# Reordering of the top-k, layernorm-statistics and candidate steps on the vector engine, and of the weighted sums and odd-tile scores on the tensor engine, within each pipelined round

A Trainium2 kernel in raw Bass, reviewed for correctness before it was run.

## The reference

~~~python
import numpy as np
import jax
import jax.numpy as jnp
def _softmax(x, axis=-1):
    return jax.nn.softmax(x, axis=axis)
def _gelu(x):
    return jax.nn.gelu(x, approximate=True)
def _silu(x):
    return jax.nn.silu(x)
def _sigmoid(x):
    return jax.nn.sigmoid(x)
def _layernorm(x, axis=-1, eps=1e-05):
    m = jnp.mean(x, axis=axis, keepdims=True)
    v = jnp.var(x, axis=axis, keepdims=True)
    return (x - m) / jnp.sqrt(v + eps)
def _scatter_add(tgt, idx, src, axis=0):
    return tgt.at[idx].add(src)
def _segment_sum(src, seg, n):
    return jax.ops.segment_sum(src, seg, n)
kernel_name = 'mk_xattn_ffn_d1_seqx_r4_b780c4'
def setup_inputs(seed: int=0):
    np.random.seed(seed)
    _w = jnp.asarray
    def _rec_inputs():
        import jax
        import jax.numpy as jnp
        _rk = jax.random.key(seed)
        x = 7.22e-05 + 1 * jax.random.normal(jax.random.fold_in(_rk, 1), (1, 2048, 256), jnp.float32)
        _lenS = 2048 - jax.random.randint(jax.random.fold_in(_rk, 7), (1,), 0, max(1, 2048 // 4) + 1, jnp.int32)
        _lenS2 = 1601 - jax.random.randint(jax.random.fold_in(_rk, 8), (1,), 0, max(1, 1601 // 4) + 1, jnp.int32)
        _ctx_1024P = jax.random.normal(jax.random.fold_in(_rk, 11), (1, 16, 256), jnp.float32)
        _ctx_1024c = jax.random.dirichlet(jax.random.fold_in(_rk, 511), 0.3 * jnp.ones((16,), jnp.float32), (1, 1601))
        _ctx_1024t = jnp.einsum('bsk,bkd->bsd', _ctx_1024c, _ctx_1024P)
        _ctx_1024t = _ctx_1024t * jax.lax.rsqrt(jnp.mean(jnp.square(_ctx_1024t)) + 1e-12) * 0.953939
        ctx_1024 = 2.81802e-05 + 1.00001 * (_ctx_1024t + 0.3 * jax.random.normal(jax.random.fold_in(_rk, 611), (1, 1601, 256), jnp.float32))
        return (x, ctx_1024)
    x, ctx_1024 = _rec_inputs()
    def _L0_xattn_setup():
        import jax, jax.numpy as jnp
        import numpy as np
        B, T, S, D = (4, 512, 1024, 256)
        TOP_K = 32
        def _read(query, mem_state, top_k, Wq, bq, Wk, bk, Wv, bv, Wo, bo):
            b, t, d = query.shape
            s = mem_state.shape[1]
            scale = 1.0 / np.sqrt(d)
            q = query @ Wq.T + bq
            k = mem_state @ Wk.T + bk
            v = mem_state @ Wv.T + bv
            scores = jnp.einsum('btd,bsd->bts', q, k) * scale
            if top_k < s:
                vals, idx = jax.lax.top_k(scores, top_k)
                b_ix = jnp.arange(b)[:, None, None]
                t_ix = jnp.arange(t)[None, :, None]
                masked = jnp.full_like(scores, -jnp.inf)
                scores = masked.at[b_ix, t_ix, idx].set(vals)
            attn = jax.nn.softmax(scores, axis=-1)
            ctx = jnp.einsum('bts,bsd->btd', attn, v)
            return ctx @ Wo.T + bo
        key = jax.random.key(seed)
        ks = jax.random.split(key, 12)
        std = 0.02
        inp = {'query': jax.random.normal(ks[0], (B, T, D), dtype=jnp.float32), 'mem_state': jax.random.normal(ks[1], (B, S, D), dtype=jnp.float32), 'top_k': TOP_K, 'Wq': jax.random.normal(ks[2], (D, D), dtype=jnp.float32) * std, 'bq': jnp.zeros((D,), dtype=jnp.float32), 'Wk': jax.random.normal(ks[3], (D, D), dtype=jnp.float32) * std, 'bk': jnp.zeros((D,), dtype=jnp.float32), 'Wv': jax.random.normal(ks[4], (D, D), dtype=jnp.float32) * std, 'bv': jnp.zeros((D,), dtype=jnp.float32), 'Wo': jax.random.normal(ks[5], (D, D), dtype=jnp.float32) * std, 'bo': jnp.zeros((D,), dtype=jnp.float32)}
        return inp
    _L0_xattn_all = _L0_xattn_setup()
    _L0_xattn_in = {k: v for k, v in _L0_xattn_all.items() if k in ('Wq', 'bq', 'Wk', 'bk', 'Wv', 'bv', 'Wo', 'bo')}
    del _L0_xattn_all
    def _L0_ffn_setup():
        import jax, jax.numpy as jnp
        import numpy as np
        EPS = 1e-05
        def rmsnorm(x):
            return x * jax.lax.rsqrt(jnp.mean(x * x, axis=-1, keepdims=True) + EPS)
        def act_quant(x):
            scale = 127.0 / jnp.clip(jnp.max(jnp.abs(x), axis=-1, keepdims=True), 1e-05)
            q = jnp.clip(jnp.round(x * scale), -128.0, 127.0) / scale
            return x + jax.lax.stop_gradient(q - x)
        def weight_quant(w):
            scale = 1.0 / jnp.clip(jnp.mean(jnp.abs(w)), 1e-05)
            q = jnp.clip(jnp.round(w * scale), -1.0, 1.0) / scale
            return w + jax.lax.stop_gradient(q - w)
        def bitlinear(x, w, b):
            xq = act_quant(rmsnorm(x))
            wq = weight_quant(w)
            return jnp.einsum('bsd,fd->bsf', xq, wq) + b
        key = jax.random.key(seed)
        k0, k1, k2 = jax.random.split(key, 3)
        B, S, D, F = (2, 2048, 256, 1024)
        x = jax.random.normal(k0, (B, S, D), dtype=jnp.float32)
        w1 = jax.random.normal(k1, (F, D), dtype=jnp.float32) * (1.0 / np.sqrt(D))
        b1 = jnp.zeros((F,), dtype=jnp.float32)
        w2 = jax.random.normal(k2, (D, F), dtype=jnp.float32) * (1.0 / np.sqrt(F))
        b2 = jnp.zeros((D,), dtype=jnp.float32)
        return {'x': x, 'w1': w1, 'b1': b1, 'w2': w2, 'b2': b2}
    _L0_ffn_all = _L0_ffn_setup()
    _L0_ffn_in = {k: v for k, v in _L0_ffn_all.items() if k in ('w1', 'b1', 'w2', 'b2')}
    del _L0_ffn_all
    return {'x': x, 'ctx_1024': ctx_1024, 'L0_xattn_Wq': _L0_xattn_in['Wq'], 'L0_xattn_bq': _L0_xattn_in['bq'], 'L0_xattn_Wk': _L0_xattn_in['Wk'], 'L0_xattn_bk': _L0_xattn_in['bk'], 'L0_xattn_Wv': _L0_xattn_in['Wv'], 'L0_xattn_bv': _L0_xattn_in['bv'], 'L0_xattn_Wo': _L0_xattn_in['Wo'], 'L0_xattn_bo': _L0_xattn_in['bo'], 'L0_ffn_w1': _L0_ffn_in['w1'], 'L0_ffn_b1': _L0_ffn_in['b1'], 'L0_ffn_w2': _L0_ffn_in['w2'], 'L0_ffn_b2': _L0_ffn_in['b2']}
def reference(x, ctx_1024, L0_xattn_Wq, L0_xattn_bq, L0_xattn_Wk, L0_xattn_bk, L0_xattn_Wv, L0_xattn_bv, L0_xattn_Wo, L0_xattn_bo, L0_ffn_w1, L0_ffn_b1, L0_ffn_w2, L0_ffn_b2):
    import jax
    import jax.numpy as jnp
    def _L0_xattn_ref(query, mem_state, top_k, Wq, bq, Wk, bk, Wv, bv, Wo, bo):
        import jax, jax.numpy as jnp
        import numpy as np
        B, T, S, D = (4, 512, 1024, 256)
        TOP_K = 32
        def _read(query, mem_state, top_k, Wq, bq, Wk, bk, Wv, bv, Wo, bo):
            b, t, d = query.shape
            s = mem_state.shape[1]
            scale = 1.0 / np.sqrt(d)
            q = query @ Wq.T + bq
            k = mem_state @ Wk.T + bk
            v = mem_state @ Wv.T + bv
            scores = jnp.einsum('btd,bsd->bts', q, k) * scale
            if top_k < s:
                vals, idx = jax.lax.top_k(scores, top_k)
                b_ix = jnp.arange(b)[:, None, None]
                t_ix = jnp.arange(t)[None, :, None]
                masked = jnp.full_like(scores, -jnp.inf)
                scores = masked.at[b_ix, t_ix, idx].set(vals)
            attn = jax.nn.softmax(scores, axis=-1)
            ctx = jnp.einsum('bts,bsd->btd', attn, v)
            return ctx @ Wo.T + bo
        return _read(query, mem_state, top_k, Wq, bq, Wk, bk, Wv, bv, Wo, bo)
    def _L0_ffn_ref(x, w1, b1, w2, b2):
        import jax, jax.numpy as jnp
        import numpy as np
        EPS = 1e-05
        def rmsnorm(x):
            return x * jax.lax.rsqrt(jnp.mean(x * x, axis=-1, keepdims=True) + EPS)
        def act_quant(x):
            scale = 127.0 / jnp.clip(jnp.max(jnp.abs(x), axis=-1, keepdims=True), 1e-05)
            q = jnp.clip(jnp.round(x * scale), -128.0, 127.0) / scale
            return x + jax.lax.stop_gradient(q - x)
        def weight_quant(w):
            scale = 1.0 / jnp.clip(jnp.mean(jnp.abs(w)), 1e-05)
            q = jnp.clip(jnp.round(w * scale), -1.0, 1.0) / scale
            return w + jax.lax.stop_gradient(q - w)
        def bitlinear(x, w, b):
            xq = act_quant(rmsnorm(x))
            wq = weight_quant(w)
            return jnp.einsum('bsd,fd->bsf', xq, wq) + b
        h = bitlinear(x, w1, b1)
        h = jax.nn.gelu(h, approximate=False)
        return bitlinear(h, w2, b2)
    x = x + _L0_xattn_ref(_layernorm(x, axis=-1), ctx_1024, 32, L0_xattn_Wq, L0_xattn_bq, L0_xattn_Wk, L0_xattn_bk, L0_xattn_Wv, L0_xattn_bv, L0_xattn_Wo, L0_xattn_bo)
    x = x + _L0_ffn_ref(_layernorm(x, axis=-1), L0_ffn_w1, L0_ffn_b1, L0_ffn_w2, L0_ffn_b2)
    return x
_drawn_inputs = setup_inputs
def setup_inputs(seed=0):
    import zlib
    import numpy as np
    out = dict(_drawn_inputs(seed))
    spreads = {'L0_xattn_bq': (0.0, 0.1),
     'L0_xattn_bk': (0.0, 0.1),
     'L0_xattn_bv': (0.0, 0.1),
     'L0_xattn_bo': (0.0, 0.1),
     'L0_ffn_b1': (0.0, 0.1),
     'L0_ffn_b2': (0.0, 0.1)}
    factors = {}
    for name, (base, spread) in spreads.items():
        noise = np.random.default_rng([zlib.crc32(name.encode()), seed]).standard_normal(out[name].shape)
        drawn = base * np.exp(spread * noise) if base else spread * noise
        out[name] = jnp.asarray(drawn.astype(out[name].dtype))
    for name, factor in factors.items():
        out[name] = (out[name] * factor).astype(out[name].dtype)
    return out
~~~

## The kernel before

This version passed the check below.

Parts that the change does not touch are left out, as marked.

~~~python
from contextlib import ExitStack
import numpy as np
import concourse.bass as bass
from concourse import mybir
F32 = mybir.dt.float32
BF16 = mybir.dt.bfloat16
ALU = mybir.AluOpType
ACT = mybir.ActivationFunctionType
AX = mybir.AxisListType
P = 128
D = 256
DC = D // P
T = 2048
S = 1601
F = 1024
FB = F // P
BANK = 512
TOPK = 32
ROUNDS = TOPK // 8
TILES = T // P
PAIRS = TILES // 2
SB = -(-S // P)
S_LAST = S - (SB - 1) * P
SC = -(-S // BANK)
CHUNKS = [(c * BANK, min(BANK, S - c * BANK)) for c in range(SC)]
QUADS = [(g, min(g + 4, SB)) for g in range(0, SB, 4)]
NT = len(QUADS)
DV = D + 1
SCALE = float(D) ** -0.5
EPS = 1e-5
LOWEST = -3.4028234e38
MAGIC = 12582912.0
PIECE = 50
PIECES = S // PIECE
CAND = 8 * PIECES
TURNS = 1 + 2 + NT + 4 + 1 + NT
RESULTS = 1 + 1 + 2 + 4
ROW1, ROW2, X2S = 7, 7, 5
LOOP = (2, PAIRS - 2)
LAST_ROUND = PAIRS + 2
class Count:
    def __init__(self, per_round):
        self.per_round, self.before, self.loop = per_round, 0, None
    def next(self):
        n = self.before
        self.before += 1
        return n if self.loop is None else (self.loop - LOOP[0]) * self.per_round + n
    def enter(self, register):
        self.loop, self.entry = register, self.before
    def leave(self):
        assert self.before == self.entry + self.per_round
        self.loop = None
        self.before = self.entry + self.per_round * (LOOP[1] - LOOP[0])
def rounds(engine, do_round, counts=()):
    for r in range(LOOP[0]):
# ... lines 56 to 64 left out
def build(nc, x, ctx, Wq, bq, Wk, bk, Wv, bv, Wo, bo, w1, b1, w2, b2, out):
# ... lines 66 to 68 left out
    with ExitStack() as stack:
        def sb(name, shape, dt=F32):
            return stack.enter_context(nc.sbuf_tensor(name, shape, dt))
        def sem(name):
            return stack.enter_context(nc.semaphore(name))
        score = [stack.enter_context(nc.psum_tensor(f"score{c}", [P, BANK], F32)) for c in range(SC)]
        turn = [stack.enter_context(nc.psum_tensor(f"turn{c}", [P, BANK], F32)) for c in range(2)]
        result = [stack.enter_context(nc.psum_tensor(f"result{c}", [P, BANK], F32)) for c in range(2)]
        prep = turn + result
        W4 = {n: sb(f"w_{n}", [P, DC, D]) for n in "qkvo"}
        WT = {n: sb(f"wt_{n}", [P, DC, D]) for n in "qko"}
# ... lines 80 to 154 left out
        e_ready, masked, p_ready = sem("e_ready"), sem("masked"), sem("p_ready")
        turned, turn_taken, xn_turned = sem("turned"), sem("turn_taken"), sem("xn_turned")
        result_ready, result_taken = sem("result_ready"), sem("result_taken")
        x2_step, xb_ready, bo_ready = sem("x2_step"), sem("xb_ready"), sem("bo_ready")
        row1_step, y1_ready, x2b_ready = sem("row1_step"), sem("y1_ready"), sem("x2b_ready")
# ... lines 160 to 162 left out
        JOB_WQK = 0
        JOB_CTX = JOB_WQK + 2
        NCTX = -(-SB // 2)
        JOB_K = JOB_CTX + NCTX
        JOB_MEAN = JOB_K + SC * DC
        JOB_Q0 = JOB_MEAN + 1
        JOB_WO = JOB_Q0 + 2
        JOB_WVO = JOB_WO + 1
        JOB_BVO = JOB_WVO + 1
        JOB_VO = JOB_BVO + 1
        JOB_W1 = JOB_VO + NCTX
        JOB_W2 = JOB_W1 + 4
        PREPS = JOB_W2 + 4
        PREPS_BVO = JOB_BVO + 1 - 2
        def taken_h(j, u):
            last = isinstance(j, int) and j == PAIRS - 1
            return j * RESULTS + (4 if last else 5) + 2 * u
        def taken_out(j, u):
# ... lines 181 to 231 left out
        def _(pool):
# ... lines 233 to 249 left out
            def normalise(j):
                wait_apart(pool, ln1_step, (j + 1) * 4)
                pool.tensor_scalar(ln1_r[:, 0, :], ln1_mv[:, :, 1], EPS, None, ALU.add).then_inc(ln1_row, 1)
                pool.wait_ge(ln1_row, j * 2 + 1)
                pool.tensor_tensor(ln1_r[:, 1, :], ln1_r[:, 0, :], minus_half[:, :], ALU.pow).then_inc(ln1_row, 1)
# ... lines 255 to 261 left out
            def row_scales_1(j):
# ... lines 263 to 275 left out
                step(pool.tensor_tensor(sc, inverse, r, ALU.mult))
                step(pool.tensor_scalar(dq, step_size, wmean[:, 0:1], None, ALU.mult))
            def quantise_1(j):
                for u in range(2):
# ... lines 280 to 291 left out
            def row_scales_2(j):
# ... lines 293 to 306 left out
                step(pool.tensor_tensor(sc, inverse, r, ALU.mult))
                step(pool.tensor_scalar(dq, step_size, wmean[:, 1:2], None, ALU.mult))
            normalise(0)
            pool.wait_ge(prep_ready, JOB_Q0 + 1)
# ... lines 311 to 335 left out
        def _(act):
# ... lines 337 to 346 left out
            for k, n in enumerate("kq"):
                taken(JOB_WQK + k, WT[n][:, :, :], bank(JOB_WQK + k)[:, :].rearrange("p (c o) -> p c o", c=DC))
            for k in range(NCTX):
                n = min(2 * P, S - 2 * k * P)
# ... lines 351 to 363 left out
            for c in range(SC):
                copy_scores(1, 1, c)
            taken(JOB_WO, WT["o"][:, :, :], bank(JOB_WO)[:, :].rearrange("p (c o) -> p c o", c=DC))
            taken(JOB_WVO, wvoT[:, :, :], bank(JOB_WVO)[:, :].rearrange("p (c o) -> p c o", c=DC))
            taken(JOB_BVO, bvo_bc[:, :], bank(JOB_BVO)[:, 0:D])
# ... lines 369 to 380 left out
            turns = Count(TURNS)
            def take_turn(dst, cols, parts=1, bias=None):
                k = turns.before % 2
                act.wait_ge(turned, turns.next() + 1)
                src = turn[k][0:dst.shape[0], 0:cols]
                if parts > 1:
                    src = src.rearrange("p (b n) -> p b n", b=parts)
                if bias is None:
                    act.activation(dst, src, ACT.Copy).then_inc(turn_taken, 1)
                else:
                    act.activation(dst, src, ACT.Identity, bias=bias).then_inc(turn_taken, 1)
            def take_weights(q):
                lo, hi = QUADS[q]
# ... lines 394 to 399 left out
            def do_round(r, stage):
# ... lines 401 to 432 left out
                if stage < PAIRS:
                    exp_all(r * 2 + 1, 1)
                    for q in range(NT):
                        take_weights(q)
                if stage >= 2:
# ... lines 438 to 442 left out
                        for h in range(2):
                            take_turn(y2T[:, h * 4:h * 4 + 4, u * P:(u + 1) * P], BANK, 4, unmagic_col[:, 0:1])
                if 1 <= stage <= PAIRS:
                    take_turn(y1T[:, :, :], 2 * D, DC, unmagic_col[:, 0:1])
            rounds(act, do_round, [turns])
        @block.vector
        def _(dve):
            def ln1_part_stats(j):
                dve.wait_ge(x_in_done, (j + 1) * 32)
                for u in range(2):
                    dve.bn_stats(ln1_part[:, u, :], x_in[:, u, :]).then_inc(ln1_step, 1)
            def ln1_stats(j):
                for u in range(2):
                    wait_apart(dve, ln1_step, j * 4 + u + 1)
                    dve.bn_aggr(ln1_mv[:, u, :], ln1_part[:, u, :]).then_inc(ln1_step, 1)
            def candidates(t, u, part=0, parts=1):
                if part == 0:
                    wait_apart(dve, s_copied, (t + 1) * SC)
                for k in range(part * PIECES // parts, (part + 1) * PIECES // parts):
                    end = (k + 1) * PIECE if k < PIECES - 1 else S
                    ins = dve.max(cand[:, u, 8 * k:8 * k + 8], s_sb[:, u, k * PIECE:end])
                if part == parts - 1:
                    ins.then_inc(cand_ready, 1)
            TOPK_STEPS = 2 * ROUNDS - 1
            def best_8(t, u, k):
                if k == 0:
                    wait_apart(dve, cand_ready, t + 1)
                else:
                    wait_apart(dve, topk_step, t * TOPK_STEPS + 2 * k)
                dve.max(best[:, k, :], cand_left[:, :] if k else cand[:, u, :]).then_inc(topk_step, 1)
                if k == 0:
                    dve.wait_ge(topk_step, t * TOPK_STEPS + 1)
                    dve.tensor_scalar(neg_max[:, u:u + 1], best[:, 0, 0:1], -SCALE, None,
                                      ALU.mult).then_inc(max_ready, 1)
            def drop_8(t, u, k):
                wait_apart(dve, topk_step, t * TOPK_STEPS + 2 * k + 1)
                dve.match_replace(cand_left[:, :], best[:, k, :], cand_left[:, :] if k else cand[:, u, :],
                                  LOWEST).then_inc(topk_step, 1)
            SETTLE_STEPS = 8
            def settled(t, n):
                dve.wait_ge(settle_step, t * SETTLE_STEPS + n)
            def count_kept(t, u):
                least = best[:, ROUNDS - 1, 7:8]
                dve.wait_ge(topk_step, (t + 1) * TOPK_STEPS)
                dve.tensor_scalar(cand_ge[:, :], cand[:, u, :], least, 0.0, ALU.is_ge, ALU.add,
                                  accum_out=counts[:, 0:1]).then_inc(settle_step, 1)
                dve.wait_ge(settle_step, t * SETTLE_STEPS + 1)
                dve.tensor_scalar(cand_ge[:, 0:PIECES], cand[:, u, 7:CAND:8], least, 0.0, ALU.is_ge, ALU.add,
                                  accum_out=counts[:, 1:2]).then_inc(settle_step, 1)
            def doubts(t):
                settled(t, 2)
                dve.scalar_tensor_tensor(doubt[:, 0:1], counts[:, 0:1], float(TOPK), counts[:, 1:2], ALU.subtract,
                                         ALU.add).then_inc(settle_step, 1)
            def doubts_in_row(t):
                settled(t, 3)
                dve.transpose(doubt_row[:, 0:32], doubt[:, :]).then_inc(settle_step, 1)
            def gather_doubts(t):
                settled(t, 4)
                for k in range(1, 4):
                    dve.tensor_copy(doubt_row[0:1, 32 * k:32 * k + 32],
                                    doubt_row[32 * k:32 * k + 1, 0:32]).then_inc(settle_step, 1)
            def largest_doubt(t, u):
                settled(t, 7)
                dve.tensor_reduce(doubtful[:, u:u + 1], doubt_row[0:1, :], AX.X, ALU.max).then_inc(settle_step, 1)
            def weigh(t, u):
                dve.wait_ge(e_ready, t + 1)
                dve.scalar_tensor_tensor(e_all[:, u, :], s_sb[:, u, :], best[:, ROUNDS - 1, 7:8], e_all[:, u, :],
                                         ALU.is_ge, ALU.mult).then_inc(masked, 1)
                wait_apart(dve, settle_step, (t + 1) * SETTLE_STEPS)
                left = dve.value_load(doubtful[0:1, u:u + 1], min_val=0, max_val=2 * CAND)
                with dve.If(left > 0):
                    dve.sem_clear(general_step)
                    for k in range(ROUNDS):
                        src = s_left[:, :] if k else s_sb[:, u, :]
                        if k:
                            dve.wait_ge(general_step, 2 * k)
                        dve.max(best_of_all[:, :], src).then_inc(general_step, 1)
                        dve.wait_ge(general_step, 2 * k + 1)
                        dve.match_replace(s_left[:, :], best_of_all[:, :], src, LOWEST).then_inc(general_step, 1)
                    dve.wait_ge(general_step, 2 * ROUNDS)
                    dve.wait_ge(masked, t + 1)
                    dve.scalar_tensor_tensor(e_all[:, u, :], s_left[:, :], LOWEST, e_all[:, u, :], ALU.is_equal,
                                             ALU.mult).then_inc(general_step, 1)
                    dve.wait_ge(general_step, 2 * ROUNDS + 1)
                with dve.Else():
                    pass
                dve.wait_ge(masked, t + 1)
                dve.sem_inc(p_ready, 1)
            results = Count(RESULTS)
            def take_result():
                k, n = results.before % 2, results.next() + 1
                dve.wait_ge(result_ready, n)
                return result[k], n
            def attended(t, u, n):
                base = t * X2S
                if n == 0:
                    x2_bank[0], x2_bank[1] = take_result()
                    dve.wait_ge(xb_ready, t + 1)
                    dve.reciprocal(inv_sum[:, u:u + 1], x2_bank[0][:, D:DV]).then_inc(x2_step, 1)
                if n == 1:
                    if not isinstance(t, int) or t >= 2:
                        dve.wait_ge(x2_kept_ready, t - u)
                    dve.wait_ge(x2_step, base + 1)
                    dve.scalar_tensor_tensor(x2[:, u, :], x2_bank[0][:, 0:D], inv_sum[:, u:u + 1], x_res[:, u, :],
                                             ALU.mult, ALU.add).then_inc(result_taken, 1)
                if n == 2:
                    dve.wait_ge(result_taken, x2_bank[1])
                    dve.bn_stats(ln2_part[:, u, :], x2[:, u, :]).then_inc(x2_step, 1)
                if n == 3:
                    wait_apart(dve, x2_step, base + 2)
                    dve.bn_aggr(ln2_mv[:, u, :], ln2_part[:, u, :]).then_inc(x2_step, 1)
                if n == 4:
                    dve.wait_ge(x2_step, base + 3)
                    dve.tensor_scalar(cen[:, u, :], x2[:, u, :], ln2_mv[:, u, 0:1], None,
                                      ALU.subtract).then_inc(x2_step, 1)
                if n == 5:
                    dve.wait_ge(x2_step, base + 4)
                    dve.tensor_reduce(cen_max[:, u:u + 1], cen[:, u, :], AX.X, ALU.max,
                                      apply_absolute_value=True).then_inc(x2_step, 1)
            x2_bank = [None, None]
            X2_PARTS = 6
            def hidden(j):
                dve.wait_ge(row1_step, (j + 1) * ROW1)
                for u in range(2):
                    for h in range(2):
                        bank, _ = take_result()
                        dve.scalar_tensor_tensor(g[:, u, h * BANK:(h + 1) * BANK], bank[:, :], row1[:, 6, u:u + 1],
                                                 b1_bc[:, h * BANK:(h + 1) * BANK], ALU.mult,
                                                 ALU.add).then_inc(result_taken, 1)
            def gelu_max(j, u):
                dve.wait_ge(g_ready, j * 2 + u + 1)
                dve.tensor_reduce(g_max[:, u:u + 1], g[:, u, :], AX.X, ALU.max,
                                  apply_absolute_value=True).then_inc(g_max_ready, 1)
            def output(j, u):
                dve.wait_ge(x2b_ready, (j + 1) * 2)
                if not isinstance(j, int) or j > 0:
                    dve.wait_ge(stored, j * 32)
                bank, _ = take_result()
                dve.scalar_tensor_tensor(o_sb[:, u, :], bank[:, 0:D], row2[:, 6, u:u + 1],
                                         x2b[:, u, :], ALU.mult, ALU.add).then_inc(result_taken, 1)
            dve.memset(doubt[:, :], 0.0).then_inc(doubt_cleared, 1)
            dve.wait_ge(doubt_cleared, 1)
            for j in range(2):
                ln1_part_stats(j)
                ln1_stats(j)
            dve.wait_ge(const_ready, 6)
            dve.wait_ge(bias_in, 6 * 16)
            for c in range(DC):
                dve.tensor_scalar(bv_bc[:, c, :], ones[:, :], bv_col[:, c:c + 1], None, ALU.mult).then_inc(bv_spread, 1)
            dve.wait_ge(wff_in, 32)
            for k, w in enumerate((w1_sb, w2_sb)):
                dve.tensor_reduce(wsum[:, k:k + 1], w[:, :, :], AX.XY, ALU.add,
                                  apply_absolute_value=True).then_inc(wsum_ready, 1)
            dve.wait_ge(prep_ready, JOB_MEAN + 1)
            dve.tensor_scalar(wmean[:, :], prep[JOB_MEAN % 4][:, 0:2], 1.0 / (D * F), 1e-5,
                              ALU.mult, ALU.max).then_inc(wscale_step, 1)
            dve.wait_ge(wscale_step, 1)
            dve.reciprocal(winv[:, :], wmean[:, :]).then_inc(wscale_step, 1)
            dve.wait_ge(wscale_step, 2)
            for k, w in enumerate((w1_sb, w2_sb)):
                dve.tensor_scalar(w[:, :, :], w[:, :, :], winv[:, k:k + 1], MAGIC, ALU.mult,
                                  ALU.add).then_inc(wscale_step, 1)
                dve.wait_ge(wscale_step, 3 + k)
                dve.tensor_scalar(w[:, :, :], w[:, :, :], MAGIC + 1.0, MAGIC - 1.0, ALU.min,
                                  ALU.max).then_inc(ternary_ready, 1)
            candidates(0, 0)
            def do_round(r, stage):
                attention, x2_now, late = stage < PAIRS, 1 <= stage <= PAIRS, 2 <= stage
                if attention:
                    best_8(r * 2, 0, 0)
                if stage + 2 < PAIRS:
                    ln1_part_stats(r + 2)
                if attention:
                    drop_8(r * 2, 0, 0)
                if stage + 2 < PAIRS:
                    ln1_stats(r + 2)
                if attention:
                    best_8(r * 2, 0, 1)
                    drop_8(r * 2, 0, 1)
                    best_8(r * 2, 0, 2)
                    drop_8(r * 2, 0, 2)
                    best_8(r * 2, 0, 3)
                    count_kept(r * 2, 0)
                    doubts(r * 2)
                    doubts_in_row(r * 2)
                    gather_doubts(r * 2)
                    largest_doubt(r * 2, 0)
                    weigh(r * 2, 0)
                    candidates(r * 2 + 1, 1)
                if late:
                    gelu_max(r - 2, 0)
                    gelu_max(r - 2, 1)
                if x2_now:
                    attended(r * 2 - 1, 1, 0)
                if attention:
                    best_8(r * 2 + 1, 1, 0)
                if x2_now:
                    attended(r * 2 - 1, 1, 1)
                if attention:
                    drop_8(r * 2 + 1, 1, 0)
                if x2_now:
                    attended(r * 2 - 1, 1, 2)
                if attention:
                    best_8(r * 2 + 1, 1, 1)
                if x2_now:
                    attended(r * 2 - 1, 1, 3)
                if attention:
                    drop_8(r * 2 + 1, 1, 1)
                if x2_now:
                    attended(r * 2 - 1, 1, 4)
                if attention:
                    best_8(r * 2 + 1, 1, 2)
                if x2_now:
                    attended(r * 2 - 1, 1, 5)
                if attention:
                    drop_8(r * 2 + 1, 1, 2)
                if attention:
                    best_8(r * 2 + 1, 1, 3)
                    count_kept(r * 2 + 1, 1)
                    doubts(r * 2 + 1)
                    doubts_in_row(r * 2 + 1)
                    gather_doubts(r * 2 + 1)
                    largest_doubt(r * 2 + 1, 1)
                    weigh(r * 2 + 1, 1)
                for n in range(X2_PARTS):
                    if stage + 1 < PAIRS:
                        candidates(r * 2 + 2, 0, n, X2_PARTS)
                    if attention:
                        attended(r * 2, 0, n)
                if late:
                    output(r - 2, 0)
                    output(r - 2, 1)
                if x2_now:
                    hidden(r - 1)
            rounds(dve, do_round, [results])
        @block.tensor
        def _(pe):
            def prep_bank(n):
                if n >= 4:
                    pe.wait_ge(prep_taken, taken_before(n - 3))
                if n - 4 == JOB_MEAN:
                    pe.wait_ge(wscale_step, 1)
                return prep[n % 4]
            def taken_before(n):
                return n - (n > JOB_Q0 + 1) - (n > JOB_MEAN)
            def prep_turn(n, blocks):
                bank = prep_bank(n)
                for k, (src, at) in enumerate(blocks):
                    rows = src.shape[0]
                    ins = pe.transpose(bank[:, at:at + rows], src, ident[0:rows, 0:rows])
                ins.then_inc(prep_ready, 1)
            def weights_T(n, name):
                prep_turn(n, [(W4[name][:, o, c * P:(c + 1) * P], c * D + o * P) for c in range(DC) for o in range(DC)])
            def project(n0, w):
                for k in range(SC * DC):
                    (at, n), o = CHUNKS[k // DC], k % DC
                    bank = prep_bank(n0 + k)
                    for c in range(DC):
                        ins = pe.matmul(bank[:, 0:n], WT[w][:, c, o * P:(o + 1) * P], ctxT[:, c, at:at + n],
                                        start=(c == 0), stop=(c == DC - 1))
                    ins.then_inc(prep_ready, 1)
            def scores(t, u, c):
                at, n = CHUNKS[c]
                if u or not isinstance(t, int) or t > 0:
                    pe.wait_ge(s_copied, (t - 1) * SC + c + 1)
                for k in range(DC):
                    ins = pe.matmul(score[c][:, 0:n], qT[:, k, u * P:(u + 1) * P], kT[:, k, at:at + n],
                                    start=(k == 0), stop=(k == DC - 1))
                ins.then_inc(s_ready, 1)
            pe.wait_ge(ident_ready, 2)
            pe.wait_ge(wqk_in, 32)
            weights_T(JOB_WQK, "k")
            weights_T(JOB_WQK + 1, "q")
            for k in range(NCTX):
                if k == 0:
                    pe.wait_ge(ctx_in, 48)
                blocks = []
                for b in range(2 * k, min(2 * k + 2, SB)):
                    rows = P if b < SB - 1 else S_LAST
                    blocks += [(ctx_sb[0:rows, b, c * P:(c + 1) * P], c * D + (b - 2 * k) * P) for c in range(DC)]
                prep_turn(JOB_CTX + k, blocks)
            pe.wait_ge(prep_taken, JOB_K)
            project(JOB_K, "k")
            pe.wait_ge(wsum_ready, 2)
            pe.wait_ge(const_ready, 6)
            pe.matmul(prep_bank(JOB_MEAN)[:, 0:2], ones[:, :], wsum[:, :], start=True, stop=True).then_inc(prep_ready, 1)
            pe.wait_ge(xn_ready, 2)
            prep_turn(JOB_Q0, [(xn[:, u, c * P:(c + 1) * P], c * D + u * P) for c in range(DC) for u in range(2)])
            bank = prep_bank(JOB_Q0 + 1)
            pe.wait_ge(prep_taken, taken_before(JOB_Q0 + 1))
            for o in range(DC):
                for c in range(DC):
                    ins = pe.matmul(bank[:, o * 2 * P:(o + 1) * 2 * P], WT["q"][:, c, o * P:(o + 1) * P], xnT[:, c, :],
                                    start=(c == 0), stop=(c == DC - 1))
            ins.then_inc(prep_ready, 1)
            pe.wait_ge(q_ready, DC)
            for c in range(SC):
                scores(0, 0, c)
            for c in range(SC):
                scores(1, 1, c)
            pe.wait_ge(wvo_in, 32)
            weights_T(JOB_WO, "o")
            pe.wait_ge(prep_taken, taken_before(JOB_WO + 1))
            bank = prep_bank(JOB_WVO)
            for i in range(DC):
                for c in range(DC):
                    ins = pe.matmul(bank[:, i * D:(i + 1) * D], W4["v"][:, c, i * P:(i + 1) * P], WT["o"][:, c, :],
                                    start=(c == 0), stop=(c == DC - 1))
            ins.then_inc(prep_ready, 1)
            bank = prep_bank(JOB_BVO)
            pe.wait_ge(bv_spread, DC)
            for c in range(DC):
                ins = pe.matmul(bank[:, 0:D], bv_bc[:, c, :], WT["o"][:, c, :], start=(c == 0), stop=(c == DC - 1))
            ins.then_inc(prep_ready, 1)
            pe.wait_ge(prep_taken, taken_before(JOB_WVO + 1))
            for k in range(NCTX):
                bank = prep_bank(JOB_VO + k)
                for b in range(2 * k, min(2 * k + 2, SB)):
                    rows = P if b < SB - 1 else S_LAST
                    at = (b - 2 * k) * D
                    for c in range(DC):
                        ins = pe.matmul(bank[0:rows, at:at + D], ctxT[:, c, b * P:b * P + rows], wvoT[:, c, :],
                                        start=(c == 0), stop=(c == DC - 1))
                ins.then_inc(prep_ready, 1)
            pe.wait_ge(ternary_ready, 1)
            for k in range(4):
                c, b = k // 2, k % 2 * 4
                prep_turn(JOB_W1 + k, [(w1_sb[:, b + i, c * P:(c + 1) * P], i * P) for i in range(4)])
            pe.wait_ge(ternary_ready, 2)
            for k in range(4):
                c, b = k // 2, k % 2 * 4
                prep_turn(JOB_W2 + k, [(w2_sb[:, c, (b + i) * P:(b + i + 1) * P], i * P) for i in range(4)])
            pe.wait_ge(prep_taken, taken_before(PREPS))
            turns, results = Count(TURNS), Count(RESULTS)
            def turn_bank():
                k, first = turns.before % 2, turns.loop is None and turns.before < 2
                n = turns.next()
                if not first:
                    pe.wait_ge(turn_taken, n - 1)
                return turn[k]
            def result_bank():
                k, first = results.before % 2, results.loop is None and results.before < 2
                n = results.next()
                if not first:
                    pe.wait_ge(result_taken, n - 1)
                return result[k]
            def turn_weights(u, q):
                bank = turn_bank()
                lo, hi = QUADS[q]
                for b in range(lo, hi):
                    n = P if b < SB - 1 else S_LAST
                    ins = pe.transpose(bank[0:n, (b - lo) * P:(b - lo + 1) * P],
                                       e_all[:, u, b * P:b * P + n], ident[:, :])
                ins.then_inc(turned, 1)
            def weighted(bank, q, landed):
                pe.wait_ge(turn_taken, landed)
                lo, hi = QUADS[q]
                for b in range(lo, hi):
                    n = P if b < SB - 1 else S_LAST
                    ins = pe.matmul(bank[:, 0:DV], pT[0:n, b * P:(b + 1) * P], vo[0:n, b, :],
                                    start=(b == 0), stop=(b == SB - 1))
                return ins
            def turn_y2(u, h):
                bank = turn_bank()
                for k in range(4):
                    ins = pe.transpose(bank[:, k * P:(k + 1) * P], y2[:, u, (h * 4 + k) * P:(h * 4 + k + 1) * P],
                                       ident[:, :])
                ins.then_inc(turned, 1)
            def turn_pair(src):
                bank = turn_bank()
                for c in range(DC):
                    for u in range(2):
                        ins = pe.transpose(bank[:, c * D + u * P:c * D + (u + 1) * P], src[:, u, c * P:(c + 1) * P],
                                           ident[:, :])
                ins.then_inc(turned, 1)
            def turned_so_far():
                n = turns.before
                return n if turns.loop is None else (turns.loop - LOOP[0]) * TURNS + n
            def sum_weighted(landed):
                bank = result_bank()
                for q in range(NT):
                    ins = weighted(bank, q, landed[q])
                ins.then_inc(result_ready, 1)
            def do_round(r, stage):
                more, before, late = stage + 1 < PAIRS, 1 <= stage <= PAIRS, stage >= 2
                landed = [None] * NT
                if before:
                    pe.wait_ge(p_ready, r * 2)
                    for q in range(2):
                        turn_weights(1, q)
                        landed[q] = turned_so_far()
                if more:
                    pe.wait_ge(xn_ready, (r + 2) * 2)
                    turn_pair(xn)
                    xn_landed = turned_so_far()
                if before:
                    turn_weights(1, 2)
                    landed[2] = turned_so_far()
                if more:
                    for o in range(DC):
                        bank = turn_bank()
                        if o == 0:
                            pe.wait_ge(turn_taken, xn_landed)
                            pe.sem_inc(xn_turned, 1)
                        for c in range(DC):
                            ins = pe.matmul(bank[:, 0:2 * P], WT["q"][:, c, o * P:(o + 1) * P],
                                            xnT[:, c, :], start=(c == 0), stop=(c == DC - 1))
                        ins.then_inc(turned, 1)
                    queries_landed = turned_so_far()
                if before:
                    turn_weights(1, 3)
                    landed[3] = turned_so_far()
                    sum_weighted(landed)
                if more:
                    pe.wait_ge(turn_taken, queries_landed)
                    for c in range(SC):
                        scores(r * 2 + 2, 0, c)
                if stage < PAIRS:
                    pe.wait_ge(p_ready, r * 2 + 1)
                    for q in range(NT):
                        turn_weights(0, q)
                        landed[q] = turned_so_far()
                        if more:
                            scores(r * 2 + 3, 1, q)
                    sum_weighted(landed)
                if late:
                    for u in range(2):
                        pe.wait_ge(y2_ready, (r - 2) * 2 + u + 1)
                        for h in range(2):
                            turn_y2(u, h)
                    for u in range(2):
                        bank = result_bank()
                        pe.wait_ge(turn_taken, turned_so_far() - 2 + 2 * u)
                        for b in range(FB):
                            ins = pe.matmul(bank[:, 0:D], y2T[:, b, u * P:(u + 1) * P], w2T[:, b, :],
                                            start=(b == 0), stop=(b == FB - 1))
                        ins.then_inc(result_ready, 1)
                if before:
                    pe.wait_ge(y1_ready, r * 2)
                    turn_pair(y1)
                    y1_landed = turned_so_far()
                    for u in range(2):
                        for h in range(2):
                            bank = result_bank()
                            if u == h == 0:
                                pe.wait_ge(turn_taken, y1_landed)
                            for c in range(DC):
                                ins = pe.matmul(bank[:, :], y1T[:, c, u * P:(u + 1) * P],
                                                w1T[:, c, h * BANK:(h + 1) * BANK], start=(c == 0), stop=(c == DC - 1))
                            ins.then_inc(result_ready, 1)
            rounds(pe, do_round, [turns, results])
_INS = ["x", "ctx_1024", "L0_xattn_Wq", "L0_xattn_bq", "L0_xattn_Wk", "L0_xattn_bk", "L0_xattn_Wv", "L0_xattn_bv",
        "L0_xattn_Wo", "L0_xattn_bo", "L0_ffn_w1", "L0_ffn_b1", "L0_ffn_w2", "L0_ffn_b2"]
def kernel(**inputs):
    from concourse import bacc
    from concourse.bass_utils import run_bass_kernel_spmd
    nc = bacc.Bacc("TRN2", target_bir_lowering=False, num_devices=1)
    arrays, args = {}, []
    for name in _INS:
        a = np.ascontiguousarray(inputs[name])
        arrays[f"in_{name}"] = a
        args.append(nc.dram_tensor(f"in_{name}", a.shape, mybir.dt.from_np(a.dtype), kind="ExternalInput").ap())
    args.append(nc.dram_tensor("out", (1, T, D), F32, kind="ExternalOutput").ap())
    build(nc, *args)
    r = run_bass_kernel_spmd(nc, [arrays], core_ids=[0])
    return r.results[0]["out"]
~~~

## The change

The change shortens stalls in the software-pipelined attention and FFN rounds. On the vector engine the first top-k steps run before a later pair's layernorm statistics (`r + 2`). The candidate search is cut into twelve parts, and the attended output is handled only in the second half of them, which gives the tensor engine more time to produce it. On the tensor engine each quarter of a weighted sum is issued as soon as its transposed weights should have landed, and the odd tile's four score chunks are spread as filler between the later waits of the round.

~~~diff
--- before.py
+++ after.py
@@ -609,19 +609,19 @@
             def do_round(r, stage):
                 attention, x2_now, late = stage < PAIRS, 1 <= stage <= PAIRS, 2 <= stage
                 if attention:
                     best_8(r * 2, 0, 0)
+                    drop_8(r * 2, 0, 0)
+                    best_8(r * 2, 0, 1)
+                    drop_8(r * 2, 0, 1)
+                    best_8(r * 2, 0, 2)
                 if stage + 2 < PAIRS:
                     ln1_part_stats(r + 2)
                 if attention:
-                    drop_8(r * 2, 0, 0)
+                    drop_8(r * 2, 0, 2)
                 if stage + 2 < PAIRS:
                     ln1_stats(r + 2)
                 if attention:
-                    best_8(r * 2, 0, 1)
-                    drop_8(r * 2, 0, 1)
-                    best_8(r * 2, 0, 2)
-                    drop_8(r * 2, 0, 2)
                     best_8(r * 2, 0, 3)
                     count_kept(r * 2, 0)
                     doubts(r * 2)
                     doubts_in_row(r * 2)
@@ -663,13 +663,13 @@
                     doubts_in_row(r * 2 + 1)
                     gather_doubts(r * 2 + 1)
                     largest_doubt(r * 2 + 1, 1)
                     weigh(r * 2 + 1, 1)
-                for n in range(X2_PARTS):
+                for n in range(2 * X2_PARTS):
                     if stage + 1 < PAIRS:
-                        candidates(r * 2 + 2, 0, n, X2_PARTS)
-                    if attention:
-                        attended(r * 2, 0, n)
+                        candidates(r * 2 + 2, 0, n, 2 * X2_PARTS)
+                    if attention and n >= X2_PARTS:
+                        attended(r * 2, 0, n - X2_PARTS)
                 if late:
                     output(r - 2, 0)
                     output(r - 2, 1)
                 if x2_now:
@@ -817,60 +817,72 @@
                 ins.then_inc(turned, 1)
             def turned_so_far():
                 n = turns.before
                 return n if turns.loop is None else (turns.loop - LOOP[0]) * TURNS + n
-            def sum_weighted(landed):
-                bank = result_bank()
-                for q in range(NT):
-                    ins = weighted(bank, q, landed[q])
-                ins.then_inc(result_ready, 1)
             def do_round(r, stage):
                 more, before, late = stage + 1 < PAIRS, 1 <= stage <= PAIRS, stage >= 2
-                landed = [None] * NT
                 if before:
                     pe.wait_ge(p_ready, r * 2)
-                    for q in range(2):
-                        turn_weights(1, q)
-                        landed[q] = turned_so_far()
+                    turn_weights(1, 0)
+                    landed_0 = turned_so_far()
+                    turn_weights(1, 1)
+                    landed_1 = turned_so_far()
+                    bank = result_bank()
+                    weighted(bank, 0, landed_0)
                 if more:
                     pe.wait_ge(xn_ready, (r + 2) * 2)
                     turn_pair(xn)
                     xn_landed = turned_so_far()
                 if before:
                     turn_weights(1, 2)
-                    landed[2] = turned_so_far()
+                    landed_2 = turned_so_far()
+                    weighted(bank, 1, landed_1)
                 if more:
                     for o in range(DC):
-                        bank = turn_bank()
+                        bank_q = turn_bank()
                         if o == 0:
                             pe.wait_ge(turn_taken, xn_landed)
                             pe.sem_inc(xn_turned, 1)
                         for c in range(DC):
-                            ins = pe.matmul(bank[:, 0:2 * P], WT["q"][:, c, o * P:(o + 1) * P],
+                            ins = pe.matmul(bank_q[:, 0:2 * P], WT["q"][:, c, o * P:(o + 1) * P],
                                             xnT[:, c, :], start=(c == 0), stop=(c == DC - 1))
                         ins.then_inc(turned, 1)
                     queries_landed = turned_so_far()
                 if before:
+                    weighted(bank, 2, landed_2)
                     turn_weights(1, 3)
-                    landed[3] = turned_so_far()
-                    sum_weighted(landed)
+                    landed_3 = turned_so_far()
                 if more:
                     pe.wait_ge(turn_taken, queries_landed)
                     for c in range(SC):
                         scores(r * 2 + 2, 0, c)
+                if before:
+                    weighted(bank, 3, landed_3).then_inc(result_ready, 1)
                 if stage < PAIRS:
                     pe.wait_ge(p_ready, r * 2 + 1)
-                    for q in range(NT):
-                        turn_weights(0, q)
-                        landed[q] = turned_so_far()
-                        if more:
-                            scores(r * 2 + 3, 1, q)
-                    sum_weighted(landed)
+                    turn_weights(0, 0)
+                    landed_0 = turned_so_far()
+                    turn_weights(0, 1)
+                    landed_1 = turned_so_far()
+                    bank = result_bank()
+                    weighted(bank, 0, landed_0)
+                    turn_weights(0, 2)
+                    landed_2 = turned_so_far()
+                    turn_weights(0, 3)
+                    landed_3 = turned_so_far()
+                    weighted(bank, 1, landed_1)
+                    weighted(bank, 2, landed_2)
+                    weighted(bank, 3, landed_3).then_inc(result_ready, 1)
+                if more:
+                    scores(r * 2 + 3, 1, 0)
                 if late:
                     for u in range(2):
                         pe.wait_ge(y2_ready, (r - 2) * 2 + u + 1)
                         for h in range(2):
                             turn_y2(u, h)
+                if more:
+                    scores(r * 2 + 3, 1, 1)
+                if late:
                     for u in range(2):
                         bank = result_bank()
                         pe.wait_ge(turn_taken, turned_so_far() - 2 + 2 * u)
                         for b in range(FB):
@@ -880,17 +892,21 @@
                 if before:
                     pe.wait_ge(y1_ready, r * 2)
                     turn_pair(y1)
                     y1_landed = turned_so_far()
+                if more:
+                    scores(r * 2 + 3, 1, 2)
+                if before:
+                    pe.wait_ge(turn_taken, y1_landed)
                     for u in range(2):
                         for h in range(2):
                             bank = result_bank()
-                            if u == h == 0:
-                                pe.wait_ge(turn_taken, y1_landed)
                             for c in range(DC):
                                 ins = pe.matmul(bank[:, :], y1T[:, c, u * P:(u + 1) * P],
                                                 w1T[:, c, h * BANK:(h + 1) * BANK], start=(c == 0), stop=(c == DC - 1))
                             ins.then_inc(result_ready, 1)
+                        if more and u == 0:
+                            scores(r * 2 + 3, 1, 3)
             rounds(pe, do_round, [turns, results])
 _INS = ["x", "ctx_1024", "L0_xattn_Wq", "L0_xattn_bq", "L0_xattn_Wk", "L0_xattn_bk", "L0_xattn_Wv", "L0_xattn_bv",
         "L0_xattn_Wo", "L0_xattn_bo", "L0_ffn_w1", "L0_ffn_b1", "L0_ffn_w2", "L0_ffn_b2"]
 def kernel(**inputs):
~~~

## The check

The check is the build for the chip, then a run in the instruction-level simulator with its race detector on. The run must end, and the outputs must be finite and agree with the reference within bounds. The ways it can end:

A. it passes
B. a data race: two accesses to the same memory (SBUF, PSUM or DRAM) that nothing orders, a PSUM bank conflict among them
C. a semaphore race: a wait that different increments can meet, or an increment or clear that is not ordered with a wait and can change what the wait sees
D. deadlock or hang: instructions wait on each other for ever, whether the build finds the cycle, the simulator stops, or the run times out
E. NaN or inf turns up in an output or on the way
F. wrong values: finite, but they differ from the reference by more than the check allows
G. a read of memory that was never written or still holds another tile's data, or an access out of bounds
H. the build refuses the kernel: no space, an operand or instruction that the hardware rules do not allow, or a check of the builder such as low-precision accumulation
I. the chip stops the program with an error

## The review, before the run

**Vector engine, top-k order.** `best_8` and `drop_8` wait only on `cand_ready` and `topk_step`, which this engine raises itself. Moving `ln1_part_stats(r + 2)` and `ln1_stats(r + 2)` behind three of them adds no foreign dependency. One `drop_8` still separates the two. Safe.

**Candidates in twelve parts.** `PIECES` is 32, so the bounds `part * 32 // 12` give two or three pieces per part and no part is empty. The last part covers 29 to 31, so `ins` is bound when `cand_ready` is raised. `attended(r * 2, 0, n - X2_PARTS)` still runs n = 0..5 in order, so the `x2_step` counts hold. Safe.

**Result banks.** The order of `result_bank()` calls is unchanged: odd sum, even sum, two outputs, four hidden. It matches `take_result`. The earlier claim waits for the previous round's hidden results, which need nothing from the tensor engine's current round. `bank_q` no longer overwrites `bank`. Each accumulation keeps its bank to itself while other matmuls go to other banks; the Trainium skill's PSUM page makes a start clear only its own bank. Safe.

**Turn banks and `pT`.** The order of turns is unchanged at 16 per round, so parity holds. Every `weighted` call has its own landed count. `pT` is rewritten only after a later `turned`, which follows the last `weighted` of the previous tile on the tensor engine. Matmuls finish in program order there (the Trainium skill's TensorE page). Safe.

**`qT` and `xnT`.** All score matmuls still precede the next round's query matmuls. Safe.

**Score chunks: the least trusted place.** The old loop issued `scores(r * 2 + 3, 1, q)` for all four q whenever `more` held. Now chunks 0, 1 and 2 sit under plain `if more:`. Chunk 3 sits in `if more and u == 0:` inside `for u in range(2)` inside `if before:`. `before` is `1 <= stage <= PAIRS`. At stage 0, `more` is true (1 < 8) and `before` is false, so `scores(3, 1, 3)` is never issued.

Each `scores` call raises `s_ready` once.
- The preamble issues tiles 0 and 1, which gives 8.
- Round 0 issues tile 2, which gives 12.
- Round 0 then issues three chunks of tile 3, which gives 15 instead of 16.

The scalar engine's copy code is hidden. Since `s_copied` is counted as `t * SC + c + 1`, its wait on `s_ready` is almost certainly the same count. Copying tile 3, chunk 3 then needs 16.

If the tile 3 copies precede the odd weights in the scalar engine's round 1, it stops there. The tensor engine stops at `weighted(bank, 0, landed_0)`, whose `turn_taken` the scalar engine can no longer raise.

If they come later, `scores(4, 0, 0)` supplies the 16. Tile 3 then gets tile 2's stale 65 columns from `score[3]`. Tile 4 ends with `s_ready` at 19, while its chunk 3 copy needs 20.

That copy precedes `take_weights` of the even tile on the scalar engine. The old tensor order, which waited for chunk 0 between `turn_weights(0, 0)` and `turn_weights(0, 1)`, could not have run otherwise, and no copy appears in the visible `take_weights` loop. The next increment is `scores(5, 1, 0)`, now placed after the even tile's `weighted(bank, 0, landed_0)`, which waits for `take_weights(0)`. The two engines wait on each other.

Either order stops in round 1. Sixty-four score chunks are expected and 63 are issued. The stale values never reach an output, because the run stalls first. No unordered access arises before that: the stale read of `score[3]` is still ordered before `scores(4, 0, 3)` by its `s_copied` wait.

**Numerics, shapes, space.** No operand, dtype or allocation changes.

Chances: A 3%, B 1%, C 1%, D 92%, E 0.5%, F 1.5%, G 0.5%, H 0.4%, I 0.1%.

Forecast: D

## The result

The version deadlocked.

~~~text
DeadlockException: Deadlock detected!
simulate(): machine quiescent with 31 timeline(s) still parked — deadlock:
  core 0 I-1394: parked on SemWait { wait: SyncWait { sync_type: semaphore, id: 129, ant_name: Some("e_ready"), wait_mode: sem_ge_imm, wait_value: Some(3), wait_reg: None }, receive_overhead_ns: 7 }
  core 0 I-1397: parked on DeviceAcquire { device: Engine { engine: DVE, component: WAIT_STAGE }, role: OTHER, parts: DeviceParts { mask: 65535, mode: 0 } }
  core 0 I-252: parked on SemWait { wait: SyncWait { sync_type: semaphore, id: 134, ant_name: Some("xn_turned"), wait_mode: sem_ge_imm, wait_value: Some(2), wait_reg: None }, receive_overhead_ns: 8 }
  core 0 I-2823: parked on DeviceAcquire { device: Engine { engine: PE, component: WAIT_STAGE }, role: OTHER, parts: DeviceParts { mask: 65535, mode: 0 } }
  core 0 I-2823: parked on SemWait { wait: SyncWait { sync_type: semaphore, id: 133, ant_name: Some("turn_taken"), wait_mode: sem_ge_imm, wait_value: Some(8), wait_reg: None }, receive_overhead_ns: 29 }
  core 0 I-2824: parked on DeviceAcquire { device: Engine { engine: PE, component: WAIT_STAGE }, role: OTHER, parts: DeviceParts { mask: 65535, mode: 0 } }
  core 0 I-2825: parked on DeviceAcquire { device: Engine { engine: PE, component: WAIT_STAGE }, role: OTHER, parts: DeviceParts { mask: 65535, mode: 0 } }
  core 0 I-2826: parked on DeviceAcquire { device: Engine { engine: PE, component: WAIT_STAGE }, role: OTHER, parts: DeviceParts { mask: 65535, mode: 0 } }
  core 0 I-2828: parked on DeviceAcquire { device: Engine { engine: PE, component: WAIT_STAGE }, role: OTHER, parts: DeviceParts { mask: 65535, mode: 0 } }
  core 0 I-705: parked on SemWait { wait: SyncWait { sync_type: semaphore, id: 122, ant_name: Some("s_ready"), wait_mode: sem_ge_imm, wait_value: Some(16), wait_reg: None }, receive_overhead_ns: 8 }
  core 0 I-707: parked on DeviceAcquire { device: Engine { engine: Activation, component: WAIT_STAGE }, role: OTHER, parts: DeviceParts { mask: 65535, mode: 0 } }
  core 0 I-709: parked on DeviceAcquire { device: Engine { engine: Activation, component: WAIT_STAGE }, role: OTHER, parts: DeviceParts { mask: 65535, mode: 0 } }
  core 0 I-711: parked on DeviceAcquire { device: Engine { engine: Activation, component: WAIT_STAGE }, role: OTHER, parts: DeviceParts { mask: 65535, mode: 0 } }
  core 0 I-713: parked on DeviceAcquire { device: Engine { engine: Activation, component: WAIT_STAGE }, role: OTHER, parts: DeviceParts { mask: 65535, mode: 0 } }
[cut]
~~~

## The repair

A later version passed the same check. Against the failing version:

~~~diff
--- before.py
+++ after.py
@@ -812,18 +812,25 @@
                 bank = turn_bank()
                 for c in range(DC):
                     for u in range(2):
                         ins = pe.transpose(bank[:, c * D + u * P:c * D + (u + 1) * P], src[:, u, c * P:(c + 1) * P],
                                            ident[:, :])
                 ins.then_inc(turned, 1)
             def turned_so_far():
                 n = turns.before
                 return n if turns.loop is None else (turns.loop - LOOP[0]) * TURNS + n
+            def up(u):
+                for h in range(2):
+                    bank = result_bank()
+                    for c in range(DC):
+                        ins = pe.matmul(bank[:, :], y1T[:, c, u * P:(u + 1) * P],
+                                        w1T[:, c, h * BANK:(h + 1) * BANK], start=(c == 0), stop=(c == DC - 1))
+                    ins.then_inc(result_ready, 1)
             def do_round(r, stage):
                 more, before, late = stage + 1 < PAIRS, 1 <= stage <= PAIRS, stage >= 2
                 if before:
                     pe.wait_ge(p_ready, r * 2)
                     turn_weights(1, 0)
                     landed_0 = turned_so_far()
                     turn_weights(1, 1)
                     landed_1 = turned_so_far()
                     bank = result_bank()
@@ -891,27 +898,23 @@
                         ins.then_inc(result_ready, 1)
                 if before:
                     pe.wait_ge(y1_ready, r * 2)
                     turn_pair(y1)
                     y1_landed = turned_so_far()
                 if more:
                     scores(r * 2 + 3, 1, 2)
                 if before:
                     pe.wait_ge(turn_taken, y1_landed)
-                    for u in range(2):
-                        for h in range(2):
-                            bank = result_bank()
-                            for c in range(DC):
-                                ins = pe.matmul(bank[:, :], y1T[:, c, u * P:(u + 1) * P],
-                                                w1T[:, c, h * BANK:(h + 1) * BANK], start=(c == 0), stop=(c == DC - 1))
-                            ins.then_inc(result_ready, 1)
-                        if more and u == 0:
-                            scores(r * 2 + 3, 1, 3)
+                    up(0)
+                if more:
+                    scores(r * 2 + 3, 1, 3)
+                if before:
+                    up(1)
             rounds(pe, do_round, [turns, results])
 _INS = ["x", "ctx_1024", "L0_xattn_Wq", "L0_xattn_bq", "L0_xattn_Wk", "L0_xattn_bk", "L0_xattn_Wv", "L0_xattn_bv",
         "L0_xattn_Wo", "L0_xattn_bo", "L0_ffn_w1", "L0_ffn_b1", "L0_ffn_w2", "L0_ffn_b2"]
 def kernel(**inputs):
     from concourse import bacc
     from concourse.bass_utils import run_bass_kernel_spmd
     nc = bacc.Bacc("TRN2", target_bir_lowering=False, num_devices=1)
     arrays, args = {}, []
     for name in _INS:
~~~

## Which parts matter

Each of these was run through the same check:

- only the part of the repair at lines 821 to 821 (from `def do_round(r, stage):`) of the failing version: deadlocked, as before

## Why

**The fault.** Chunk 3 of the odd tile's scores was placed under a condition that is false in the first round:

`if before:` … `for u in range(2):` … `if more and u == 0:` … `scores(r * 2 + 3, 1, 3)`

`before` is `1 <= stage <= PAIRS` and `more` is `stage + 1 < PAIRS`. At stage 0 `more` holds and `before` does not. Chunks 0, 1 and 2 of tile 3 stand under plain `if more:` and are issued; chunk 3 is not. The old loop issued all four chunks inside `if stage < PAIRS:`, which holds at stage 0.

**The count.** Each `scores` call raises `s_ready` by one. The preamble gives 8 (tiles 0 and 1), and round 0 gives 4 for tile 2 and 3 for tile 3, which makes 15. The tool shows I-705 parked on `s_ready` with `wait_value: Some(16)`, and the instructions numbered just after it (I-707 to I-713) parked on the Activation engine. With `SC` = 4, that is tile 3, chunk 3.

**Tensor engine.** Round 0 makes seven turns: one for `turn_pair(xn)`, two for the queries and four for the even weights. In round 1 `turn_weights(1, 0)` is turn 8, so `landed_0` is 8. `turn_weights(1, 1)` needs `turn_taken` at 7. The first wait for 8 is then in `weighted(bank, 0, landed_0)`, which matches the `turn_taken` wait with `wait_value: Some(8)`. The next `s_ready` increment, `scores(r * 2 + 2, 0, c)`, comes later in that round.

**Scalar engine.** The tensor engine got past the wait for 7, so all seven takes of round 0 are done. After `take_weights(q)` the printed body has nothing left to do at stage 0, so the stuck copy belongs to round 1. It stands in code order before the take that would raise `turn_taken` to 8.

**The cycle.** The scalar engine waits at the copy for a score that the tensor engine issues only after its own wait. The tensor engine waits for a take that stands behind the copy.

**The other waiters.** The wait for `e_ready` at 3 fits `weigh` of tile 2, in round 1, and follows from the stuck scalar engine. The wait for `xn_turned` at 2 needs the increment that the tensor engine makes after `weighted(bank, 0, landed_0)`.

**The repair.** What removes the fault is `scores(r * 2 + 3, 1, 3)` under its own `if more:`. Round 0 now issues the fourth chunk and `s_ready` reaches 16. Over the kernel the chunks go from 63 back to 64. This is a cure: the missing instruction exists again.

The function `up` and the calls `up(0)` and `up(1)` only let the two halves of the hidden matmuls stand on either side of that block. In rounds where both conditions hold the instruction order is unchanged; where `more` is false it is also unchanged. Only stage 0 differs. The run of the part at `def do_round(r, stage):`, which adds `up` without calling it, deadlocked as before, as expected of a function that emits nothing.

A smaller repair would keep the failing loop and add `if more and not before: scores(r * 2 + 3, 1, 3)` after it (not run).

The vector engine's new order, the twelve candidate parts and the early `weighted` calls remain in the version that passed, so they are not the cause.

**Not settled.** The scalar engine's copy code is left out. Its place is inferred from the semaphore values. The engine that waits on `xn_turned` is not named in the message, and the list of parked timelines is cut.

## On a chip

Yes: the missing `s_ready` increment is a property of the code, so on a chip the scalar and tensor engines would also wait on each other until the execution timeout. The Trainium skill's page on debugging hangs names an unsatisfiable set of semaphore waits as a cause of kernel hangs; no chip run is shown.

## The review in hindsight

The review was right. The deciding step was to evaluate both conditions at stage 0: "At stage 0, `more` is true (1 < 8) and `before` is false, so `scores(3, 1, 3)` is never issued." It then counted `s_ready` to 15 against a need of 16, which is the value in the tool's message.

The scalar engine's copy code was left out, so the review worked through both possible orders. The run took the first: a stop before the odd weights, with the tensor engine at `weighted(bank, 0, landed_0)`. The second branch, with stale columns and `s_ready` at 19 against 20, did not occur. Both branches ended in the same letter, so the forecast did not depend on which of the two orders the hidden lines hold; it did rest on the assumption that the hidden copies wait on `s_ready` by the count of tile and chunk, which the value 16 bears out. One count is off without effect: `ln1_part_stats` and `ln1_stats` each moved behind four more top-k steps, not three. No flaw that bears on the forecast shows in the argument.

## What to carry to other kernels

When a loop that issues signalling instructions is unrolled and its pieces are spread over other blocks, evaluate the guard of each new place at the first and last trips of the pipeline, not only in the steady state. A filler instruction must keep its own condition and not inherit that of the block it is tucked into. Count the increments over the whole kernel before and after: here 64 score chunks became 63, and one missing increment stopped the engines.
